# A change to a kernel

A Trainium2 kernel in raw Bass. Each change is traced through the code before it is run; then its result is given, and at the end why.

## The inputs

The reference program's inputs, by name, type and shape:

~~~text
x: int32 [8, 1024]
L0_tok_embed_table: float32 [256, 128]
L0_tok_conv_w: float32 [128, 8, 2]
L0_tok_proj_w: float32 [64, 128]
L0_tok_proj_b: float32 [64]
L0_attn_W_ih_0: float32 [256, 64]
L0_attn_W_hh_0: float32 [256, 256]
L0_attn_b_ih_0: float32 [256]
L0_attn_b_hh_0: float32 [256]
L0_attn_W_ih_1: float32 [256, 256]
L0_attn_W_hh_1: float32 [256, 256]
L0_attn_b_ih_1: float32 [256]
L0_attn_b_hh_1: float32 [256]
L0_attn_fc_w: float32 [64, 256]
L0_attn_fc_b: float32 [64]
L0_ffn_attention_mask: float32 [8, 1, 1, 1024]
L0_ffn_wr: float32 [64, 1]
L0_ffn_br: float32 [1]
L0_ffn_w1: float32 [64, 256]
L0_ffn_b1: float32 [256]
L0_ffn_w2: float32 [256, 64]
L0_ffn_b2: float32 [64]
L1_attn_Wk1: float32 [64, 64]
L1_attn_bk1: float32 [64]
L1_attn_Wk2: float32 [64, 64]
L1_attn_bk2: float32 [64]
L1_attn_Wq1: float32 [64, 64]
L1_attn_bq1: float32 [64]
L1_attn_Wq2: float32 [64, 64]
L1_attn_bq2: float32 [64]
L1_attn_Wv: float32 [64, 64]
L1_attn_bv: float32 [64]
L1_attn_ln_w: float32 [64]
L1_attn_ln_b: float32 [64]
L1_attn_Wo: float32 [64, 64]
L1_attn_bo: float32 [64]
L1_ffn_Wg: float32 [64, 8]
L1_ffn_bg: float32 [8]
L1_ffn_bias: float32 [8]
L1_ffn_W1: float32 [8, 64, 128]
L1_ffn_b1: float32 [8, 128]
L1_ffn_W2: float32 [8, 128, 64]
L1_ffn_b2: float32 [8, 64]
~~~

## The kernel

This version passes the check below. Parts that the changes do not touch are left out, as marked.

~~~python
from contextlib import ExitStack
import numpy as np
import concourse.bass as bass
from concourse import mybir
ALU = mybir.AluOpType
ACT = mybir.ActivationFunctionType
F32 = mybir.dt.float32
F16 = mybir.dt.float16
BF16 = mybir.dt.bfloat16
I32 = mybir.dt.int32
AX = mybir.AxisListType
P = 128
KEEP = 511
B, T = 8, 1024
D = 64
H = 256
KH = H // P
# ... lines 18 to 20 left out
NE, HE = 8, 128
U = 4
RINGS = (128, 256)
LATE = U + 1
OFF = 2 * U + 2
EPS = 1e-5
MAGIC = 1.5 * 2.0 ** 23
W_FF1, W_KQ1, W_V, W_G, W_E1, W_WR, W_END = W_AT = 0, 256, 384, 448, 456, 1480, 1481
S_L0, S_L1, S_FC, S_TAB, S_PROJ, S_FF1, S_KQ1, S_V, S_G, S_E1, S_WR, S_END = range(12)
OPEN = 1
UNIT = 128
# ... lines 32 to 37 left out
        self.cur, self.xc, self.sq, self.nrm = (sb(f"{name}_{i}", [P, n, D]) for i in ("cur", "xc", "sq", "nrm"))
        self.xs = sb(f"{name}_xs", [P, n, 2, D], F16)
        self.stat = sb(f"{name}_stat", [P, 5, n])
    def each(self, i):
        return self.stat[:, i, :].unsqueeze(2).to_broadcast([P, self.n, D])
class Signals:
    def __init__(self, sem, name):
        (self.begun, self.summed, self.centred, self.squared, self.variance, self.rstd, self.normal, self.high,
         self.split, self.turned, self.copied) = (sem(f"{name}_{n}") for n in (
             "begun", "summed", "centred", "squared", "variance", "rstd", "normal", "high", "split", "turned", "copied"))
class Chain:
    def __init__(self, eng, sem):
        self.eng, self.sem, self.base, self.n, self.i, self.per = eng, sem, 0, 0, None, 0
    def __call__(self, ins):
        ins.then_inc(self.sem, 1)
        self.n += 1
        at = self.base + self.n
        self.eng.wait_ge(self.sem, at if self.i is None else self.i * self.per + at)
# ... lines 56 to 60 left out
def build(nc, a, out, kept):
    with ExitStack() as ctx:
        def sb(name, shape, dt=F32):
            return ctx.enter_context(nc.sbuf_tensor(name, shape, dt))
        def sem(name):
            return ctx.enter_context(nc.semaphore(name))
        banks = [ctx.enter_context(nc.psum_tensor(f"bank{2 * i}{2 * i + 1}", [P, 1024], F32)) for i in range(4)]
        bank = [banks[i // 2][:, i % 2 * 512:i % 2 * 512 + 512] for i in range(8)]
# ... lines 69 to 75 left out
        xt = sb("xt", [P, B * T], F16)
# ... lines 77 to 79 left out
        eye16 = sb("eye16", [P, P], F16)
# ... lines 81 to 89 left out
        bias = sb("bias", [P, 2 * H + 2 * D], BF16)
# ... lines 91 to 94 left out
        inv = sb("inv", [P, S_END])
        stat = sb("stat", [P, 8, 8])
        fcb = sb("fcb", [P, D])
        nhalf = sb("nhalf", [P, TT])
# ... lines 99 to 106 left out
        s_mxt, s_mxd, s_mxa = (sem(f"largest_weights_{n}") for n in ("turned", "diagonal", "spread"))
# ... lines 108 to 121 left out
        s_nrm = sem("normalised")
        s_xc, s_sq, s_var, s_rstd, s_xh, s_xs, s_tr, s_xt = (
# ... lines 124 to 137 left out
            sem(n) for n in ("router_ready", "router_turned", "router_copied", "router_spread", "router_kept",
                             "enough_above", "digit_counted"))
        s_thr, s_thr_all, s_above, s_rank8 = (
            sem(n) for n in ("threshold", "threshold_spread", "above_ready", "places_counted"))
        s_kq, s_kqg, s_ph, s_th, s_thr_r, s_v, s_vr = (
            sem(n) for n in ("kq_hidden", "kq_gelu", "kq_phase", "kq_tanh", "phase_kept", "values_summed", "values_kept"))
# ... lines 144 to 150 stand in the diff
                                                            "att_row_added"))
        s_gt, s_lg, s_rank, s_lm, s_ex, s_wgt, s_wgt_t, s_wgt_c, s_wgt_out, s_wgt_rows = (
            sem(n) for n in ("gates_summed", "gates_biased", "gates_compared", "gates_shifted", "gates_exp",
                             "weights_ready_for_turn", "weights_turned", "weights_copied", "weights_in_dram",
                             "weight_rows_loaded"))
        s_wide_row = [sem(f"weights_of_expert{e}_loaded") for e in range(NE)]
# ... lines 157 to 159 left out
        opened = (*s_hi, *s_lo, s_tr, s_xt, s_xs)
# ... lines 161 to 164 left out
        wkq2 = sb("wkq2", [P, P])
# ... lines 166 to 181 left out
        def tmp(name, shape, dt=F32):
            return ph.enter_context(nc.sbuf_tensor(name, shape, dt))
# ... lines 184 to 229 left out
        def spread(x):
            return x.unsqueeze(2).to_broadcast([P, TT, D])
        def rows(x):
            return x.unsqueeze(1).to_broadcast([P, TT, D])
        def tokens(x):
            return x.rearrange("p (t d) -> p t d", t=TT)
        def norm_high(act, n, k):
            act.wait_ge(s_nrm, n + 1)
            act.wait_ge(s_tr, OPEN + k)
            act.activation(xs[:, :, 0, :], nrm[:, :, :], ACT.Copy).then_inc(s_xh, 1)
        def norm_low(dve, k):
            dve.wait_ge(s_xh, k + 1)
            dve.tensor_tensor(xs[:, :, 1, :], nrm[:, :, :], xs[:, :, 0, :], ALU.subtract).then_inc(s_xs, 1)
        def norm_turn(pe, dst, k):
            pe.wait_ge(s_xs, OPEN + k + 1)
            pe.wait_ge(s_xt, OPEN + k)
# ... lines 246 to 248 left out
            mm.then_inc(s_tr, 1)
        def norm_copy(act, dst, src, k):
            act.wait_ge(s_tr, OPEN + k + 1)
            act.activation(dst, src.bitcast(F16)[:, 0:T], ACT.Copy).then_inc(s_xt, 1)
        def mean_of(dve, link, r, total):
            link(dve.reduce_sum(total, r.cur[:, :, :], AX.X))
        def centre(dve, r, g, total):
            dve.scalar_tensor_tensor(r.xc[:, :, :], total.unsqueeze(2).to_broadcast([P, r.n, D]), -1.0 / D,
                                     r.cur[:, :, :], ALU.mult, ALU.add).then_inc(g.centred, 1)
        def square(act, r, g, k):
            act.wait_ge(g.centred, k + 1)
            act.activation(r.sq[:, :, :], r.xc[:, :, :], ACT.Square, scale=D ** -0.5).then_inc(g.squared, 1)
        def variance(dve, r, g, k):
            dve.wait_ge(g.squared, k + 1)
            dve.reduce_sum(r.stat[:, 2, :], r.sq[:, :, :], AX.X).then_inc(g.variance, 1)
        def root(pool, link, r, g, k):
            pool.wait_ge(g.variance, k + 1)
            link(pool.tensor_scalar(r.stat[:, 3, :], r.stat[:, 2, :], EPS, None, ALU.add))
            pool.tensor_tensor(r.stat[:, 4, :], r.stat[:, 3, :], nhalf[:, 0:r.n], ALU.pow).then_inc(g.rstd, 1)
        def scale(dve, r, g, k):
            dve.wait_ge(g.rstd, k + 1)
            dve.tensor_tensor(r.nrm[:, :, :], r.xc[:, :, :], r.each(4), ALU.mult).then_inc(g.normal, 1)
        def high_of(act, r, g, k, turned):
            act.wait_ge(g.normal, k + 1)
            if turned:
                act.wait_ge(g.turned, turned)
            act.activation(r.xs[:, :, 0, :], r.nrm[:, :, :], ACT.Copy).then_inc(g.high, 1)
        def low_of(dve, r, g, k):
            dve.wait_ge(g.high, k + 1)
            dve.tensor_tensor(r.xs[:, :, 1, :], r.nrm[:, :, :], r.xs[:, :, 0, :], ALU.subtract).then_inc(g.split, 1)
        def turn(pe, r, g, k, dst):
# ... lines 280 to 283 left out
            mm.then_inc(g.turned, 1)
        def turned_to(act, g, k, dst, src, n):
            act.wait_ge(g.turned, k + 1)
            act.activation(dst, src.rearrange("p (b t) -> p b t", b=n), ACT.Copy).then_inc(g.copied, 1)
# ... lines 288 to 311 left out
        def prepare_tensor(pe, m, o):
            if not 0 <= m < SUBS:
                return
            if o in CONV:
# ... lines 316 to 323 left out
                mm = pe.matmul(P_CONV[:, b * P:(b + 1) * P], tab[part][:, v, tap, :],
                               onehot[:, m % 2, v, b, tap:tap + P], start=(n == 0), stop=(n == 7),
                               skip_group_check=True)
# ... lines 327 to 337 left out
            elif o == 41:
                turn_one(pe, prep_room, 1, P_TURN).then_inc(prep.turned, 1)
        def project(pe, own, x, b, c):
            part, w = ((0, 0), (0, 1), (1, 0))[c]
            return pe.matmul(own[:, b * D:(b + 1) * D], x[part], wproj16[w][:, :], start=(c == 0), stop=(c == 2),
                             skip_group_check=True)
# ... lines 344 to 356 left out
        def prepare_vector(dve, link, m, o):
# ... lines 358 to 365 left out
            elif o == 27:
                dve.wait_ge(s_proj, m + 3)
                dve.scalar_tensor_tensor(r.cur[:, :, :], pair(P_PROJ), inv_proj[:, :], rows_of(bproj[:, :], 2),
                                         ALU.mult, ALU.add).then_inc(prep.begun, 1)
            elif o == 28:
                dve.wait_ge(prep.begun, m + 1)
                dve.reduce_sum(r.stat[:, 0, :], r.cur[:, :, :], AX.X).then_inc(prep.summed, 1)
# ... lines 373 to 385 left out
        def output_tensor(pe, m, o):
# ... lines 387 to 390 left out
            if o in turns:
                if o == turns[0]:
                    pe.wait_ge(s_lo[1], OPEN + (j + 1) * UNIT)
# ... lines 394 to 400 left out
            elif o == 77:
                turn_one(pe, done_room, 1, O_TURN).then_inc(done.turned, 1)
# ... lines 403 to 407 left out
        def output(pe, own, q, j, b, n):
            at = j * UNIT % RINGS[1]
# ... lines 410 to 412 left out
        def route(pe, j, b):
            at = b * TT + j
# ... lines 415 to 428 left out
        def output_vector(dve, link, m, o):
# ... lines 430 to 434 left out
            if o == 64:
                dve.wait_ge(s_fc, m + 1)
                dve.scalar_tensor_tensor(r.cur[:, :, :], pair(O_SUM), inv[:, S_FC:S_FC + 1], own, ALU.mult,
                                         ALU.add).then_inc(done.begun, 1)
# ... lines 439 to 466 left out
        def scales(dve, link, a, z, k):
# ... lines 468 to 471 left out
            dve.tensor_scalar(inv[:, a:z], M_ALL[:, 0:n], 2.0 ** -13, None, ALU.mult).then_inc(s_prep, 1)
        wide_at = (0, 256, 384, 448, 456, 712, 968, 1224, 1480, 1481)
        def wide_most(dve, link, c):
# ... lines 475 to 483 left out
            elif c == 9:
                dve.wait_ge(s_widest, 9)
                dve.tensor_reduce(most[:, 4:5], most[:, 4:8], AX.X, ALU.max).then_inc(s_widest, 1)
# ... lines 487 to 489 left out
        def wide_weights(dve, link, c):
            at = wide_at
# ... lines 492 to 513 left out
        def add(pe, own, w, h, steps):
# ... lines 515 to 519 left out
        def rec_tensor(pe, g):
            def low(layer, s):
                if 0 <= s < T:
                    pe.wait_ge(s_lo[layer], OPEN + s)
                    at = (s - 1) % RINGS[layer]
                    add(pe, sums(layer, s // U)[:, :, s % U, :], whh_hi[layer], h[layer],
                        lambda h, k: h[:, k, at, 1, :]).then_inc(s_sum[layer], 1)
                elif s == T and layer == 0:
                    pe.wait_ge(s_lo[layer], OPEN + T)
            def high(layer, s):
                if 0 <= s < T:
                    pe.wait_ge(s_hi[layer], OPEN + s)
                    at = (s - 1) % RINGS[layer]
                    add(pe, sums(layer, s // U)[:, :, s % U, :], whh_hi[layer], h[layer],
                        lambda h, k: h[:, k, at, 0, :]).then_inc(s_part[layer], 1)
                elif s == T:
                    pe.wait_ge(s_hi[layer], OPEN + T)
# ... lines 537 to 577 left out
        def before0(pe, n, i):
            m, part = i // 3, i % 3
            own = sums(0, n)[:, m, :, :]
            if part == 0:
                pe.matmul(own, bias[:, m * P:(m + 1) * P], ones[:, 0:U * B], start=(m == 0), stop=False,
                          skip_group_check=True)
# ... lines 584 to 588 left out
        def before1(pe, n, i):
            at = n * U % RINGS[0]
            m = i % 2
            own = sums(1, n)[:, m, :, :]
            if i < 2:
# ... lines 594 to 596 left out
                pe.matmul(own, bias[:, H + m * P:H + (m + 1) * P], ones[:, 0:U * B], start=(m == 0), stop=False,
                          skip_group_check=True)
# ... lines 599 to 603 left out
        def rec_scalar(act, g, scale):
            for part in (1, 0):
                for layer in range(2):
# ... lines 607 to 610 left out
                    if part:
                        act.wait_ge(s_sum[layer], s + 1)
                        act.activation(h_f[layer][:, s % 2, :, :], own, ACT.Tanh,
                                       scale=scale[layer]).then_inc(s_h[layer], 1)
                    else:
# ... lines 616 to 618 left out
                        act.activation(h[layer][:, :, s % RINGS[layer], 0, :], own, ACT.Tanh,
                                       scale=scale[layer]).then_inc(s_hi[layer], 1)
# ... lines 621 to 658 left out
        def rec_pool(pool, link, g):
# ... lines 660 to 662 left out
            if k == 2 and o == 24:
                pool.wait_ge(s_prep, 4)
                own = bias[0:ROWS, B_V:B_V + D]
                pool.tensor_tensor(own, own, scl[0:ROWS, S_V:S_V + 1].to_broadcast([ROWS, D]), ALU.mult).then_inc(s_wide, 1)
# ... lines 667 to 698 left out
        rph = hi_space.bitcast(F32)
        vv = xr[:, :, :].rearrange("p b t -> p (b t)").bitcast(F32).rearrange("p (n d) -> p n d", d=D)
        yw = tmp("yw", [P, NT, D + 1])
        weigh = tmp("weigh", [P, NT])
        xc2 = tmp("xc2", [P, 2, TT, D + 1])
        nrmw = tmp("nrmw", [P, TT, D + 1])
        xc, nrm = xc2[:, 0, :, 0:D], nrmw[:, :, 0:D]
        sq = tmp("sq", [P, TT, D])
        tmp8 = tmp("tmp8", [P, TT, D + 1])
        xs = tmp("xs", [P, TT, 2, D], F16)
        whole = tmp("whole", [P, T])
        ntb, nsq = tmp("ntb", [P, 512]), tmp("nsq", [P, 512])
        gel = tmp("gel", [P, 2, KH, 512])
# ... lines 712 to 727 left out
        sm = gel[:, :, :, :].rearrange("p a b (t k) -> p a (b t) k", k=P)
# ... lines 729 to 733 left out
        gr = gel[:, :, :, :].rearrange("p e h t -> p e (h t)")
        weighted = gp[:, :, :, :].rearrange("p e h t -> p e (h t)")
        gst = tmp("gst", [P, 3, TT])
        wide = rph.rearrange("p (e t) -> p e t", e=NE)
        weight_rows = whole[0:NE, :]
        slots = NE * B
        by_seq = lambda x: x.rearrange("p (b t) -> p b t", b=B)
        unit_at = lambda u, i: (u % 4 * 2 + i, u // 4)
        kept_at = lambda u: yw[:, u % 4 * 2 * TT:(u % 4 + 1) * 2 * TT, :].rearrange("p (s h i) d -> p h i s d", s=2, h=2)[
            :, u // 4, :, :, :]
        turned_sums = banks[3][:, :].rearrange("p (i x) -> p i x", x=256)[:, :, 0:2 * (D + 1)].rearrange(
            "p i (h d) -> p i h d", h=2)
# ... lines 746 to 751 stand in the diff
            def some_ids(sp, m):
                j, b0 = place(m + 4)
                sp.dma_start(ids[:, m % 4, :, :],
                             a["x"][b0:b0 + 2, j * UNIT - 1:(j + 1) * UNIT].partition_broadcast(P)).then_inc(
                                 s_ids[m % 4], 16)
# ... lines 757 to 765 left out
            def weights_spread(x):
                sp.wait_ge(s_wgt_c, x + 1)
                sp.dma_start(kept[x].rearrange("e (t p) -> (e t) p", p=P), wturned[:, :]).then_inc(s_wgt_out, 16)
# ... lines 769 to 771 left out
                for e in range(NE):
                    if x:
                        sp.wait_ge(s_gp, NE * (x - 1) + e + 1)
                    sp.dma_start(wide[:, e, :], kept[x, e].partition_broadcast(P)).then_inc(s_wide_row[e], 16)
                    if e == 0:
                        if x:
                            sp.wait_ge(s_b2, x)
                        sp.dma_start(weight_rows, kept[x]).then_inc(s_wgt_rows, 16)
# ... lines 780 to 791 left out
        def _(pool):
            for i, s in enumerate(opened):
                pool.memset(start[0:1, i:i + 1], 0.0).then_inc(s, OPEN)
            pool.memset(nhalf[:, :], -0.5).then_inc(s_pinit, 1)
# ... lines 796 to 798 left out
            pool.memset(bias[:, :], 0.0).then_inc(s_pinit, 1)
            pool.memset(onehot0[:, :, :, 0:1], 0.0).then_inc(s_pinit, 1)
            pool.memset(stat[:, 5, 7:8], 0.0).then_inc(s_pinit, 1)
# ... lines 802 to 804 left out
            def split_rows(a, z):
                for part in range(3):
                    link(pool.tensor_copy(bpart[0:ROWS, a:z], bsum[0:ROWS, a:z]))
                    link(pool.tensor_copy(bias[32 * part:32 * part + 1, a:z], bpart[32 * part:32 * part + 1, a:z]))
                    if part < 2:
                        link(pool.tensor_tensor(bsum[0:ROWS, a:z], bsum[0:ROWS, a:z], bpart[0:ROWS, a:z], ALU.subtract))
            def scale_rows(l):
                own = bias[0:ROWS, l * H:(l + 1) * H]
                pool.tensor_tensor(own, own, scl[0:ROWS, l:l + 1].to_broadcast([ROWS, H]), ALU.mult).then_inc(s_bias, 1)
            pool.wait_ge(s_w[5], 16 * len(loads[5]))
            for l in range(2):
                link(pool.tensor_tensor(bsum[0:ROWS, l * H:(l + 1) * H], brec[0:ROWS, 2 * l, :],
                                        brec[0:ROWS, 2 * l + 1, :], ALU.add))
# ... lines 818 to 822 left out
            for i, r in enumerate(halves_of):
# ... lines 824 to 826 left out
            scale_rows(1)
            recurrence(pool, lambda e, g: rec_pool(e, link, g))
            for i, r in enumerate(halves_of):
                root(pool, link, r, done, SUBS + i)
            pool.wait_ge(done.copied, SUBS + 2)
# ... lines 832 to 839 stand in the diff
                pool.wait_ge(s_sd, b + 1)
                pool.tensor_tensor(stat[:, 7, :], stat[:, 6, :], nhalf[:, :], ALU.pow).then_inc(s_rs, 1)
            def third_rstd(x):
                pool.wait_ge(s_var, B + x + 1)
                link(pool.tensor_scalar(stat[:, 3, :], stat[:, 2, :], EPS, None, ALU.add))
                pool.tensor_tensor(stat[:, 4, :], stat[:, 3, :], nhalf[:, :], ALU.pow).then_inc(s_rstd, 1)
# ... lines 846 to 862 left out
        def _(act):
            def table(function):
                act.activation(warm[:, :], nhalf[:, 0:1], function).then_inc(act_chain, 1)
# ... lines 866 to 887 left out
            unscale = {i: load_scale(i) for i in (S_FF1, S_KQ1, S_V, S_E1)}
            act.wait_ge(s_w[6], 16 * len(loads[6]))
            def ff_gelu(b, m):
# ... lines 891 to 893 left out
                act.activation((gel, gp)[b % 2][:, :, m, :], banks[m][:, :].rearrange("p (h t) -> p h t", h=2),
                               ACT.Gelu_apprx_tanh, bias=column(FF_B1 + m), scale=unscale[S_FF1]).then_inc(s_g, 1)
            def ff_sum(b):
# ... lines 897 to 899 left out
                act.activation(yt[:, :], bank[4][:, :], ACT.Identity, bias=column(FF_B2)).then_inc(s_yc, 1)
            def ff_kept(b):
                act.wait_ge(s_yt, b + 1)
                act.activation(kept_at(b), turned_sums, ACT.Copy).then_inc(s_ytr, 1)
            def second_square(b):
                act.wait_ge(s_xc, b + 1)
                if b:
                    act.wait_ge(s_var, b)
                act.activation(sq[:, :, :], xc2[:, b % 2, :, 0:D], ACT.Square, scale=D ** -0.5).then_inc(s_sq, 1)
            def second_high(b):
# ... lines 910 to 920 stand in the diff
                    if b:
# ... lines 922 to 936 stand in the diff
            act.activation(wt[0:NT, :], bank[4][0:NT, 0:P], ACT.Copy).then_inc(s_wtc, 1)
            ff_gelu(1, 0)
            ff_gelu(1, 1)
            act.wait_ge(s_enough, 1)
            act.activation(wall, banks[3][:, :], ACT.Copy).then_inc(s_kept, 1)
# ... lines 942 to 948 left out
            for b in (B - 3,):
# ... lines 950 to 952 left out
                second_square(0)
# ... lines 954 to 956 left out
            second_square(1)
            ff_gelu(B - 1, 1)
            second_high(0)
            ff_kept(B - 2)
            table(ACT.Gelu)
            ff_sum(B - 1)
            second_square(2)
# ... lines 964 to 985 stand in the diff
                if b >= 2:
                    act.wait_ge(s_s, 2 * b - 2)
                act.activation(phk[0:D, b % 2, :], rabs[0:D, b % 2, :], ACT.Sin, bias=col[0:D, QUARTER:QUARTER + 1],
                               scale=col[0:D, BACK:BACK + 1])
            def key_sines(b):
                act.wait_ge(s_thr_r, b + 1)
                act.activation(phk[D:P, b % 2, :], rph[0:D, b * T:(b + 1) * T], ACT.Sin,
                               scale=col[0:D, TURN:TURN + 1]).then_inc(s_phk, 1)
            def query_phasors(b):
                if b >= 2:
                    act.wait_ge(s_att, b - 1)
                act.activation(phq[0:D, b % 2, :], rabs[D:P, b % 2, :], ACT.Sin, bias=col[D:P, QUARTER:QUARTER + 1],
                               scale=col[D:P, BACK:BACK + 1])
                act.activation(phq[D:P, b % 2, :], rph[D:P, b * T:(b + 1) * T], ACT.Sin,
                               scale=col[D:P, TURN:TURN + 1]).then_inc(s_phi, 1)
            def keys_kept(b):
                for half in range(2):
# ... lines 1003 to 1005 left out
                    act.activation(kt[:, half * 4:half * 4 + 4, :].rearrange("p t k -> p (t k)"),
                                   bank[half][:, :], ACT.Copy).then_inc(s_kt, 1)
            def attention_kept(b):
# ... lines 1009 to 1011 left out
                act.activation(ntb[:, :], bank[5][:, :], ACT.Identity, scale=column(LN_W)).then_inc(s_rt, 1)
                act.activation(nsq[:, :], bank[5][:, :], ACT.Square).then_inc(s_rt, 1)
            act.wait_ge(s_row_b, 1)
            act.activation(cwb[:, :], bank[6][:, D:2 * D], ACT.Copy).then_inc(s_row_k, 1)
# ... lines 1016 to 1021 left out
            def third_square(x):
                act.wait_ge(s_xc, B + x + 1)
                act.activation(sq[:, :, :], xc[:, :, :], ACT.Square, scale=D ** -0.5).then_inc(s_sq, 1)
# ... lines 1025 to 1031 left out
            def weights_copy(x, src):
# ... lines 1033 to 1035 left out
                act.activation(wturned[:, :], src, ACT.Copy).then_inc(s_wgt_c, 1)
            def relu(n):
# ... lines 1038 to 1040 left out
                act.activation(gr[:, n % 2, :], banks[n % 2 * 2][:, :], ACT.Relu, bias=ebias[:, n % NE:n % NE + 1],
                               scale=unscale[S_E1]).then_inc(s_r, 1)
            def sum_copy(b):
# ... lines 1044 to 1046 left out
                act.activation(yt[:, :], bank[2], ACT.Copy).then_inc(s_moec, 1)
# ... lines 1048 to 1093 left out
        def _(pe):
# ... lines 1095 to 1101 left out
            for v in range(2):
                for tap in range(2):
                    mm = pe.matmul(bank[0][:, (v * 2 + tap) * P:(v * 2 + tap + 1) * P],
                                   embt[:, v * P:(v + 1) * P], wconv[:, tap, :], start=True, stop=True,
                                   skip_group_check=True)
# ... lines 1107 to 1137 left out
            pe.wait_ge(s_lo[1], OPEN + T)
# ... lines 1139 to 1158 left out
            def row_bias(bnk, at):
                pe.matmul(bnk[:, :].rearrange("p (t d) -> p t d", d=D), ones[:, :],
                          bias[:, at:at + D].unsqueeze(1).to_broadcast([P, TT, D]), start=True, stop=False,
                          skip_group_check=True)
# ... lines 1163 to 1177 left out
            def ff_turned(b):
# ... lines 1179 to 1183 left out
                for i in range(4):
                    mm = pe.matmul(banks[3][:, i * 256:i * 256 + 2 * (D + 1)], yt[:, i * P:(i + 1) * P], cmat[:, :],
                                   start=True, stop=True, skip_group_check=True)
                mm.then_inc(s_yt, 1)
            def count_digit(i):
                pe.wait_ge(s_enough, i + 1)
                pe.matmul(bank[5][:, 0:1], groupb[:, :], enough, start=True, stop=True,
                          skip_group_check=True).then_inc(s_digit, 1)
            def spread_threshold():
                pe.wait_ge(s_thr, 1)
                pe.matmul(bank[5][:, 8:8 + B], ones32[:, :], thr8, start=True, stop=True,
                          skip_group_check=True).then_inc(s_thr_all, 1)
            def count_places():
                own = bank[5][:, 128:192].rearrange("p (b t) -> p b t", t=TT)
                pe.wait_ge(s_above, 1)
                pe.matmul(bank[5][:, 128:192], trixb[:, :], equal, start=True, stop=False, skip_group_check=True)
                for s in range(1, TT):
                    pe.matmul(own[:, :, s:TT], ones[:, :], by_seq(equal)[:, :, 0:TT - s], start=False, stop=False,
                              skip_group_check=True)
                for t in range(TT):
                    mm = pe.matmul(own, ones[:, :], by_seq(above)[:, :, t:t + 1].to_broadcast([P, B, TT]), start=False,
                                   stop=(t == TT - 1), skip_group_check=True)
                mm.then_inc(s_rank8, 1)
            def second_turn(b):
# ... lines 1208 to 1217 stand in the diff
            def kq_values(b):
# ... lines 1219 to 1230 stand in the diff
            def stream(own, count):
                for _ in range(count):
                    pe.matmul(own[:, :], wx[0][:, W_FF1:W_FF1 + P], xt[:, 0:512], start=True, stop=True, skip_group_check=True)
            for i, r in enumerate(halves_of):
                stream(bank[6], 3 - i)
                turn(pe, r, done, SUBS + i, bank[5 + i].bitcast(F16))
# ... lines 1237 to 1247 left out
            for t in range(TT):
                mm = pe.matmul(banks[3][:, t * P:(t + 1) * P],
                               candidate[:, t, :, :].rearrange("p b c -> p (b c)"), wt[0:NT, :], start=True,
                               stop=True, skip_group_check=True)
            mm.then_inc(s_wall, 1)
            begun, begun_second, summed, prepared, turned = range(5)
            digits = {(0, summed): 0, (1, begun_second): 1, (1, turned): 2, (2, summed): 3, (3, begun): 4,
                      (3, prepared): 5, (4, begun_second): 6, (4, turned): 7}
# ... lines 1256 to 1258 left out
            for b in range(B):
# ... lines 1260 to 1269 left out
                digit_at(b, summed)
                if 0 < b < B - 1:
                    ff_hidden(b + 1, 1)
                elif b == B - 1:
                    second_turn(0)
# ... lines 1275 to 1300 stand in the diff
            def keys(b):
                pe.wait_ge(s_phk, b + 1)
                for half in range(2):
                    if b:
                        pe.wait_ge(s_kt, b * 2 + half - 1)
# ... lines 1306 to 1309 left out
            def scores(b):
                pe.wait_ge(s_phi, b + 1)
                for half in range(2):
                    if b:
                        pe.wait_ge(s_sm, b * 2 + half - 1)
                    for i in range(4):
                        t = half * 4 + i
                        mm = pe.matmul(bank[2 + half][:, i * P:(i + 1) * P], phk[:, b % 2, t * P:(t + 1) * P],
                                       phq[:, b % 2, t * P:(t + 1) * P], start=True, stop=True, skip_group_check=True)
                    mm.then_inc(s_s, 1)
            def memory(b):
# ... lines 1321 to 1323 left out
                for t in range(TT - 1):
                    mm = pe.matmul(bank[4][:, t * D:(t + 1) * D], kt[:, t, :], values(b, t), start=True, stop=True,
                                   skip_group_check=True)
                mm.then_inc(s_st, 1)
            def read(b):
# ... lines 1329 to 1332 left out
                for i in range(TT // 2):
                    own = [bank[5][h * D:(h + 1) * D, i * P:(i + 1) * P] for h in range(2)]
                    for h in range(2):
                        t = 2 * i + h
                        mm = pe.matmul(own[h], values(b, t), sm[:, b % 2, t, :], start=True, stop=(t == 0),
                                       skip_group_check=True)
                    for h in range(2):
                        t = 2 * i + h
                        if t:
                            mm = pe.matmul(own[h], mem[:, t, :], phq[:, b % 2, t * P:(t + 1) * P], start=False,
                                           stop=True, skip_group_check=True)
                mm.then_inc(s_att, 1)
            def project_out(b):
# ... lines 1346 to 1348 left out
                for i in range(4):
                    mm = pe.matmul(bank[7][:, i * P:(i + 1) * P], ntb[:, i * P:(i + 1) * P], wobd[:, :],
                                   start=True, stop=True, skip_group_check=True)
                pe.wait_ge(s_rt, 2 * b + 2)
                for i in range(4):
                    mm = pe.matmul(bank[6][:, 2 * i:2 * i + 2], nsq[:, i * P:(i + 1) * P], halves_one[:, :],
# ... lines 1355 to 1360 stand in the diff
            keys(0)
            scores(0)
            memory(0)
            pe.wait_ge(s_row_k, 1)
            def gates(x, dst):
                pe.wait_ge(s_xt, OPEN + B + x + 1)
# ... lines 1367 to 1372 left out
            def hidden(n):
# ... lines 1374 to 1381 left out
                if e == 0:
                    pe.wait_ge(s_xt, OPEN + B + b + 1)
                for half in range(2):
                    mm = on_norm(banks[n % 2 * 2][:, half * 512:half * 512 + 512], W_E1 + e * HE, HE, b, half)
                mm.then_inc(s_hid, 1)
            def second(n):
                b, e = divmod(n, NE)
                if e == 0:
# ... lines 1390 to 1394 left out
                    for half in range(2):
                        mm = pe.matmul(bank[2][half * D:(half + 1) * D, :], eb2[0:NE, :],
                                       weight_rows[:, half * 512:(half + 1) * 512], start=True, stop=False,
                                       skip_group_check=True)
# ... lines 1399 to 1413 left out
            for b in range(B):
# ... lines 1415 to 1432 left out
                if b == 4:
                    pe.wait_ge(s_xt, OPEN + B + 1)
# ... lines 1435 to 1458 left out
        def _(dve):
# ... lines 1460 to 1496 left out
            dve.tensor_tensor(stat[:, 5, 1:2], stat[:, 0, 6:7], stat[:, 0, 7:8], ALU.max).then_inc(s_mx, 1)
# ... lines 1498 to 1504 left out
            dve.scalar_tensor_tensor(own, stat[0:ROWS, 7, 4:5].to_broadcast([ROWS, D]), -1.0 / D, own, ALU.mult,
                                     ALU.add).then_inc(s_bvc, 1)
# ... lines 1507 to 1541 left out
            dve.tensor_scalar(wr[:, :], O_WR, inv[:, S_WR:S_WR + 1], column(WR_B), ALU.mult, ALU.add).then_inc(s_wr, 1)
# ... lines 1543 to 1546 left out
            for r in range(8):
# ... lines 1548 to 1553 left out
                link(dve.tensor_scalar(junk, wall if r else banks[3][:, :], cand.bitcast(F32), 0.0, ALU.is_ge, ALU.add, accum_out=cnt))
# ... lines 1555 to 1573 left out
            link(dve.scalar_tensor_tensor(equal_w, bank[5][:, 128:192], KEEP - 0.5, equal_w, ALU.is_lt, ALU.mult))
            link(dve.tensor_tensor(weigh[:, :], equal_w, above_w, ALU.add))
            def second_in(b):
                dve.wait_ge(s_ytr, 5 + b // 2)
                link(dve.tensor_tensor(tmp8[:, :, :], yw[:, span(b), :],
                                       weigh[:, span(b)].unsqueeze(2).to_broadcast([P, TT, D + 1]), ALU.mult))
# ... lines 1580 to 1589 stand in the diff
            def rounded(b):
                own = rph[:, b * T:(b + 1) * T]
                dve.wait_ge(s_th, 2 * b + 2)
# ... lines 1593 to 1606 stand in the diff
                dve.wait_ge(s_thr_r, b + 1)
                dve.tensor_scalar(rabs[:, b % 2, :].bitcast(I32), rph[:, b * T:(b + 1) * T].bitcast(I32), 0x7FFFFFFF, None,
                                  ALU.bitwise_and).then_inc(s_abs, 1)
            def masked(b):
                if b >= 2:
                    dve.wait_ge(s_att, b - 1)
# ... lines 1613 to 1617 left out
            def memory(b):
# ... lines 1619 to 1622 left out
                for t in range(2, TT):
                    ins = dve.tensor_tensor(mem[:, t, :], mem[:, t - 1, :], bank[4][:, (t - 1) * D:t * D], ALU.add)
# ... lines 1625 to 1627 left out
            def variance_of(b):
                dve.wait_ge(s_wo, b + 1)
                dve.scalar_tensor_tensor(stat[:, 6, :], bank[6][:, 0:TT], 1.0 / D, posr[:, :], ALU.mult,
                                         ALU.add).then_inc(s_sd, 1)
            def add_out(b):
                own, part = res[:, span(b), 0:D], tmp8[:, :, 0:D]
                link(dve.tensor_tensor(own, own, rows(cwb[:, :]), ALU.add))
                dve.wait_ge(s_rs, b + 1)
                dve.tensor_tensor(part, tokens(bank[7][:, :]), spread(stat[:, 7, :]), ALU.mult).then_inc(s_wor, 1)
                dve.wait_ge(s_wor, b + 1)
                link(dve.tensor_tensor(own, own, part, ALU.add))
            dve.tensor_scalar(lnb[:, :], ones32[:, :], column(LN_B), None, ALU.mult).then_inc(s_lnb, 1)
# ... lines 1640 to 1642 left out
            def third_centre(x):
                dve.wait_ge(s_nrm, B + x)
                dve.scalar_tensor_tensor(xc[:, :, :], spread(stat[:, 0, :]), -1.0 / D, res[:, span(x), 0:D], ALU.mult,
                                         ALU.add).then_inc(s_xc, 1)
# ... lines 1647 to 1650 left out
            def third_variance(x):
                dve.wait_ge(s_sq, B + x + 1)
                dve.reduce_sum(stat[:, 2, :], sq[:, :, :], AX.X).then_inc(s_var, 1)
            def third_scale(x):
                dve.wait_ge(s_rstd, B + x + 1)
                dve.wait_ge(s_xs, OPEN + B + x)
                dve.tensor_tensor(nrm[:, :, :], xc[:, :, :], spread(stat[:, 4, :]), ALU.mult).then_inc(s_nrm, 1)
            def third_low(x):
                norm_low(dve, B + x)
            def gate_logits(x, src):
# ... lines 1661 to 1663 left out
                dve.scalar_tensor_tensor(lg[:, :, :], src.rearrange("p (t e) -> p t e", t=TT), inv[:, S_G:S_G + 1],
                                         gate_bias[:, 0:NE].unsqueeze(1).to_broadcast([P, TT, NE]), ALU.mult,
                                         ALU.add).then_inc(s_lg, 1)
# ... lines 1667 to 1738 left out
            def add_experts(b):
                dve.wait_ge(s_moet, b + 1)
                own = res[:, span(b), 0:D].rearrange("p (h i) d -> p h i d", h=2)
                dve.tensor_tensor(own, halves(bank[7]), own, ALU.add).then_inc(s_fin, 1)
# ... lines 1743 to 1775 left out
def lay_out(inp):
# ... lines 1777 to 1797 left out
    wkq2, wobd = z(P, P), z(P, P)
# ... lines 1799 to 1809 left out
    for half in range(2):
# ... lines 1811 to 1839 left out
def kernel(**inputs):
# ... lines 1841 to 1847 left out
    kept = nc.dram_tensor("weights_kept", (B, NE, T), F32, kind="Internal").ap()
# ... lines 1849 to 1851 left out
~~~

## The check

Each version is built for the chip and then run in the instruction-level simulator with its race detector on. The run must end, and the outputs must be finite and agree with the reference within bounds. A version can fail by a data race, a semaphore race, a deadlock, NaN or inf, wrong values, a read of memory that it has not written, or a refusal by the build. The simulator fills memory that was never written with NaN and refuses most reads of bytes that still belong to an earlier tile.

## Change 1, to the kernel above

~~~diff
--- before.py
+++ after.py
@@ -144,7 +144,6 @@
         s_abs, s_phk, s_phi, s_s, s_sm, s_k, s_kt, s_st, s_mem, s_att, s_rt = (
             sem(n) for n in ("phases_absolute", "key_phasors", "phasors", "scores", "scores_masked", "keys_turned",
                              "keys_copied", "memory_added", "memory_summed", "attention_summed", "attention_kept"))
-        s_half, s_half_kept = sem("last_half_turned"), sem("last_half_kept")
         s_row_b, s_row_k, s_bvc = sem("norm_row_spread"), sem("norm_row_kept"), sem("value_bias_centred")
         s_lnb = sem("norm_bias_spread")
         s_wo, s_sd, s_rs, s_wor, s_wadd = (sem(n) for n in ("att_projected", "att_variance", "att_rstd", "att_scaled",
@@ -746,6 +745,8 @@
         FF_B1, KQ_B1, KQ_B2, LN_W, LN_B, QUARTER, WR_B, GRID, FF_B2, TURN, BACK = 0, 2, 3, 4, 5, 6, 7, 8, 9, 10, 11
         column = lambda i: col[:, i:i + 1]
         span = lambda b: bass.ds(b * TT, TT)
+        rstd_row = lambda b, i: stat[:, ((2, 3, 4), (0, 1, 5))[b % 2][i], :]
+        phase_bank = lambda b: banks[1 + b % 2 * 2]
         block = ctx.enter_context(nc.Block())
         @block.sync
         def _(sp):
@@ -832,8 +833,8 @@
             pool.memset(nrmw[:, :, D:D + 1], 0.0).then_inc(s_fcb, 1)
             def second_rstd(b):
                 pool.wait_ge(s_var, b + 1)
-                link(pool.tensor_scalar(stat[:, 3, :], stat[:, 2, :], EPS, None, ALU.add))
-                pool.tensor_tensor(stat[:, 4, :], stat[:, 3, :], nhalf[:, :], ALU.pow).then_inc(s_rstd, 1)
+                link(pool.tensor_scalar(rstd_row(b, 1), rstd_row(b, 0), EPS, None, ALU.add))
+                pool.tensor_tensor(rstd_row(b, 2), rstd_row(b, 1), nhalf[:, :], ALU.pow).then_inc(s_rstd, 1)
             for b in range(B):
                 second_rstd(b)
             def read_rstd(b):
@@ -910,11 +911,6 @@
                 norm_high(act, b, b)
             def second_copy(b):
                 norm_copy(act, xt[:, b * T:(b + 1) * T], bank[5], b)
-            def last_copy():
-                for half, (turned, kept) in enumerate(((s_half, s_half_kept), (s_tr, s_xt))):
-                    act.wait_ge(turned, 1 if half == 0 else OPEN + B)
-                    at = (B - 1) * T + half * 512
-                    act.activation(xt[:, at:at + 512], bank[5 + half].bitcast(F16)[:, 0:512], ACT.Copy).then_inc(kept, 1)
             def phase_gelu(b):
                 for half in range(2):
                     act.wait_ge(s_kq, b * 2 + half + 1)
@@ -922,15 +918,10 @@
                         act.wait_ge(s_ph, b * 2 + half - 1)
                     act.activation(gel[:, half, 0, :], bank[half][:, :], ACT.Gelu, bias=column(KQ_B1),
                                    scale=unscale[S_KQ1]).then_inc(s_kqg, 1)
-            def phase_values(b):
-                act.wait_ge(s_v, b + 1)
-                act.activation(vv[:, span(b), :], tokens(bank[4][:, :]), ACT.Identity,
-                               scale=unscale[S_V]).then_inc(s_vr, 1)
             def phase_tanh(b):
-                for half in range(2):
-                    act.wait_ge(s_ph, b * 2 + half + 1)
-                    act.activation(rph[:, b * T + half * 512:b * T + half * 512 + 512], bank[2 + half][:, :], ACT.Tanh,
-                                   bias=column(KQ_B2)).then_inc(s_th, 1)
+                act.wait_ge(s_ph, b * 2 + 2)
+                act.activation(rph[:, b * T:(b + 1) * T], phase_bank(b)[:, :], ACT.Tanh,
+                               bias=column(KQ_B2)).then_inc(s_th, 2)
             halves_scalar(act, done, SUBS, xt_by[:, :, T - UNIT:T], (bank[5], bank[6]), SUBS, lambda: ff_gelu(0, 0))
             ff_gelu(0, 1)
             act.wait_ge(s_wt, 1)
@@ -964,22 +955,17 @@
             second_copy(0)
             ff_kept(B - 1)
             second_high(1)
-            for b in range(B):
-                if 1 < b < B - 1:
-                    second_square(b + 1)
-                if b:
-                    phase_gelu(b - 1)
-                    if b > 1:
-                        second_high(b)
-                    phase_values(b - 1)
-                    phase_tanh(b - 1)
-                    if b < B - 1:
-                        second_copy(b)
-                    else:
-                        last_copy()
+            for b in range(1, B):
+                phase_gelu(b - 1)
+                if b > 1:
+                    second_high(b)
+                    phase_tanh(b - 2)
+                second_copy(b)
+                if b + 2 < B:
+                    second_square(b + 2)
             phase_gelu(B - 1)
+            phase_tanh(B - 2)
             phase_tanh(B - 1)
-            phase_values(B - 1)
             table(ACT.Sin)
             def key_cosines(b):
                 act.wait_ge(s_abs, b + 1)
@@ -1208,10 +1194,7 @@
                 norm_turn(pe, bank[5], b)
             def kq_hidden(b):
                 for half in range(2):
-                    if b == B - 1 and half == 0:
-                        pe.wait_ge(s_half_kept, 1)
-                    else:
-                        pe.wait_ge(s_xt, OPEN + b + 1)
+                    pe.wait_ge(s_xt, OPEN + b + 1)
                     if b:
                         pe.wait_ge(s_kqg, b * 2 + half - 1)
                     on_norm(bank[half][:, :], W_KQ1, P, b, half).then_inc(s_kq, 1)
@@ -1219,12 +1202,12 @@
                 if b:
                     pe.wait_ge(s_vr, b)
                 on_norm_tokens(bank[4], W_V, D, b, B_V).then_inc(s_v, 1)
-            def kq_second(b):
-                for half in range(2):
-                    pe.wait_ge(s_kqg, b * 2 + half + 1)
-                    if b:
-                        pe.wait_ge(s_th, b * 2 + half - 1)
-                    pe.matmul(bank[2 + half][:, :], wkq2[:, :], gel[:, half, 0, :], start=True, stop=True).then_inc(s_ph, 1)
+            def kq_second(b, half):
+                pe.wait_ge(s_kqg, b * 2 + half + 1)
+                if b > 1:
+                    pe.wait_ge(s_th, b * 2 - 2)
+                pe.matmul(phase_bank(b)[:, half * 512:(half + 1) * 512], wkq2[:, :], gel[:, half, 0, :], start=True,
+                          stop=True, skip_group_check=True).then_inc(s_ph, 1)
             pe.wait_ge(s_big, 1)
             for m in range(KH):
                 ff_hidden(0, m)
@@ -1275,26 +1258,15 @@
                 digit_at(b, prepared)
                 ff_turned(b)
                 digit_at(b, turned)
-            def last_turn():
-                pe.wait_ge(s_xs, OPEN + B)
-                pe.wait_ge(s_xt, OPEN + B - 1)
-                for half, signal in enumerate((s_half, s_tr)):
-                    for t in range(4):
-                        mm = pe.transpose(bank[5 + half].bitcast(F16)[:, t * P:(t + 1) * P],
-                                          xs[:, half * 4 + t, :, :].rearrange("p a d -> p (a d)"), eye16[:, :])
-                    mm.then_inc(signal, 1)
             for b in range(B):
                 kq_hidden(b)
-                if b == B - 1:
-                    kq_second(b)
+                if b < B - 1:
                     kq_values(b)
-                else:
-                    kq_values(b)
-                    kq_second(b)
-                if b + 2 < B:
+                kq_second(b, 0)
+                if 0 < b + 1 < B:
                     second_turn(b + 1)
-                elif b + 1 < B:
-                    last_turn()
+                kq_second(b, 1)
+            kq_values(B - 1)
             pe.wait_ge(s_vr, B)
             def values(b, t):
                 return vv[:, b * TT + t, :]
@@ -1355,6 +1327,7 @@
                                    start=True, stop=True, skip_group_check=True)
                 mm.then_inc(s_wo, 1)
             pe.wait_ge(s_lnb, 1)
+            pe.wait_ge(s_th, 2 * B)
             pe.matmul(bank[6][:, D:2 * D], ones[:, :], bias[:, B_O:B_O + D], start=True, stop=False, skip_group_check=True)
             pe.matmul(bank[6][:, D:2 * D], lnb[0:D, :], wobd[0:D, 0:D], start=False, stop=True,
                       skip_group_check=True).then_inc(s_row_b, 1)
@@ -1580,10 +1553,12 @@
                 dve.tensor_tensor(xc2[:, b % 2, :, :], tmp8[:, :, :], res[:, span(b), :], ALU.add).then_inc(s_xc, 1)
             def second_variance(b):
                 dve.wait_ge(s_sq, b + 1)
-                dve.reduce_sum(stat[:, 2, :], sq[:, :, :], AX.X).then_inc(s_var, 1)
+                dve.reduce_sum(rstd_row(b, 0), sq[:, :, :], AX.X).then_inc(s_var, 1)
             def second_out(b):
                 dve.wait_ge(s_rstd, b + 1)
-                dve.tensor_tensor(nrm[:, :, :], xc2[:, b % 2, :, 0:D], spread(stat[:, 4, :]), ALU.mult).then_inc(s_nrm, 1)
+                if b:
+                    dve.wait_ge(s_xs, OPEN + b)
+                dve.tensor_tensor(nrm[:, :, :], xc2[:, b % 2, :, 0:D], spread(rstd_row(b, 2)), ALU.mult).then_inc(s_nrm, 1)
                 dve.wait_ge(s_nrm, b + 1)
                 dve.tensor_tensor(res[:, span(b), :], xc2[:, b % 2, :, :], nrmw[:, :, :], ALU.add)
                 norm_low(dve, b)
@@ -1593,14 +1568,22 @@
                 link(dve.tensor_scalar(whole[:, :], own, column(GRID), column(GRID), ALU.add, ALU.subtract))
                 dve.tensor_tensor(own, own, whole[:, :], ALU.subtract).then_inc(s_thr_r, 1)
             dve.wait_ge(s_fcb, 1)
+            def values_kept(b):
+                dve.wait_ge(s_v, b + 1)
+                dve.tensor_scalar(vv[:, span(b), :], tokens(bank[4][:, :]), inv[:, S_V:S_V + 1], None,
+                                  ALU.mult).then_inc(s_vr, 1)
             second_in(0)
             second_variance(0)
+            second_in(1)
             for b in range(B):
                 if b + 1 < B:
-                    second_in(b + 1)
+                    second_variance(b + 1)
                 second_out(b)
-                if b + 1 < B:
-                    second_variance(b + 1)
+                if b + 2 < B:
+                    second_in(b + 2)
+                if b:
+                    values_kept(b - 1)
+            values_kept(B - 1)
             def absolute(b):
                 if b >= 2:
                     dve.wait_ge(s_phi, b - 1)
~~~

### Trace

**Step 1, the hunks in order.**
- `s_half`, `s_half_kept` are removed.
- `rstd_row` uses `stat` rows 2,3,4 for even b and 0,1,5 for odd b. `phase_bank` is `banks[1]` (banks 2,3) for even b and `banks[3]` (banks 6,7) for odd b.
- Pool: `second_rstd` uses the new rows.
- ACT: `last_copy` and `phase_values` go. `phase_tanh` becomes one [P,1024] instruction with `then_inc(s_th, 2)`. The batch loop is reordered.
- PE: `kq_hidden` always waits on `s_xt`. `kq_second(b, half)` writes `phase_bank(b)`. `last_turn` goes. The loop is reordered, and `s_th >= 2 * B` is added before the bank 6 row bias.
- DVE: new rows, an `s_xs` wait in `second_out`, `values_kept` (bank 4 to `vv`), reordered loop.

**Step 2, stat rows.** Does var(b+2) overwrite a row still in use? `second_out(b)` waits `s_rstd >= b + 1`, so Pool has read rows 0/1 of its triple before DVE issues var(b+2). Pool writes row index 2 for b+2 only after `s_var >= b + 3`, and that var follows out(b)'s nrm multiply, which was itself waited for by `dve.wait_ge(s_nrm, b + 1)`. For b=0 and 2: rows 2,3,4, safe. For b=1 and 3: rows 0,1,5, safe. The other printed uses of rows 0 and 5 are Pool's memset of `stat[:, 5, 7:8]` and the weight maxima, both before the search, and `third_centre`, after this phase. Users of rows 0, 1 and 5 in left-out lines cannot be checked.

**Step 3, xc2, sq, tmp8, nrm.** DVE runs in0, var0, in1, then (var1, out0, in2), (var2, out1, in3, keep0), ..., (var7, out6, keep5), (out7, keep6), keep7.
- in(b+2) writes `xc2[b%2]`. ACT's square(b) has finished, since var(b) waited `s_sq >= b + 1`. The last DVE reader is the unsignalled `res` add in out(b). Behind it come norm_low and the linked `tmp8` multiply, and the link waits for that multiply's completion. The VectorE queue is strict FIFO, so that multiply's completion covers the `res` add before it, and this write-after-read closes.
- `tmp8` is overwritten in in(b+2); its reader in in(b+1) raised `s_xc`, square(b+1) waited on that, and var(b+1) waited on the square.
- square(b+2) rewrites `sq` after `s_var >= b + 2`, so var(b+1) has read it.
- The Trainium skill's VectorE page warns that same-engine read-after-write needs a semaphore. out(b) reads `xc2` written in in(b): the chain `s_xc`, `s_sq`, `s_var`, `s_rstd` covers it.
- `nrm`: with var(b) now before out(b-1), `s_rstd` no longer orders low(b-1) before out(b). The added `s_xs >= OPEN + b` does. norm_low(b-1) itself followed `s_xh >= b`, so ACT's read is covered too.

**Step 4, ACT against DVE at the start.** ACT: square0, square1, ff_gelu(7,1), high0, ff_kept(6), ff_sum(7), square2, copy0, ff_kept(7), high1. var1 before out0 needs `s_sq` 2, from square1, which precedes high0. square1 needs in1 and var0: both issued. square2 needs in2 (`s_ytr` 6, and ff_kept(6) is seventh) and var1. in2 follows out0, whose low0 needs high0, earlier on ACT. No cycle.

**Step 5, first loop trips.** PE b=0: hidden0 (`s_xt` 2, from copy0), values0, second(0,0) after `s_kqg` 1, turn1, second(0,1). ACT b=1: gelu0, copy1, square3. turn1 needs `s_xs` 3 from low1: var2 has square2, and high1 is before the loop. copy1 gets `s_tr` 3. square3 needs in3 and var2, both ahead of keep0 on DVE. keep0 needs only values0. It closes.

**Step 6, middle trip, PE b=3.** hidden3 waits `s_xt` 5 (copy3, ACT b=3) and `s_kqg` 5,6 (gelu2, ACT b=3). values3 waits `s_vr` 3: keep2 is in DVE b=3, after out3, whose high3 is in ACT b=3 after gelu2; keep2 needs values2, already issued. second(3,0) waits `s_kqg` 7 (gelu3, ACT b=4) and `s_th` 4: tanh(0), tanh(1) give 4, and tanh1 is in ACT b=3. turn4 waits `s_xs` 6: high4 is in ACT b=4 after gelu3, and gelu3 needs only hidden3 plus `s_ph` 5,6 from second(2,·). var5 before out4 needs square5, ACT b=3. No circular wait.

**Step 7, last trip.** turn7 is in PE b=6 (`0 < 7 < 8`); copy7 in ACT b=7 gives `s_xt` 9. hidden7 waits for it, then second(7,0) waits `s_kqg` 15 and `s_th` 12 (tanh0..5, tanh5 in ACT b=7). After the loop, gelu7, tanh6 (`s_ph` 14), tanh7 (`s_ph` 16). values7 waits `s_vr` 7, keep6 in DVE b=7; keep7 raises 8 and meets `pe.wait_ge(s_vr, B)`. Squares 3..7 are issued at ACT b=1..5, each once.

**Step 8, is PSUM reused too early?** second(0) overwrites `banks[1]`: ff_gelu(7,1) precedes gelu0 in the ACT FIFO. second(1) overwrites `banks[3]`: ff_kept(7) precedes gelu1, and `s_kqg` 3 is its completion. The DVE count over `banks[3]` belongs to the search before `weigh`. For b>1, tanh(b-2) is waited for by `s_th >= 2b-2`. second(1)'s odd pair needs no such wait. At the end tanh7 reads banks 6,7 while the row bias would write bank 6; `pe.wait_ge(s_th, 2 * B)` orders it, and bank 7's projection comes later still. Bank 4 is read by DVE; values(b) waits `s_vr >= b`. Bank 5 now takes all eight fp16 transposes for b=7: 8*128*2 = 2048 bytes, one bank, and its previous copy is covered by `s_xt`.

**Step 9, gel and banks 0,1.** gelu(b) half waits `s_ph >= 2b+half-1`, which is exactly second(b-1, half). hidden(b) half waits the same count of `s_kqg`. The order half 0, turn, half 1 leaves counts unchanged.

**Step 10, operands.** `values_kept` reads fp32 PSUM, writes SBUF fp32, and scales by the [P,1] `inv` column: legal, one PSUM tensor. It computes the removed Identity's product, with `B_V` already in the sum. `inv` is DVE's own early result. `vv` aliases `xr`; PE's and ACT's earlier work is ordered through `s_v` and `s_xt`. The other users of `xr` are left out. The tanh spans two banks, as the passing `ff_gelu` does, within ScalarE's 4K PSUM free limit.

**Step 11, is `then_inc(s_th, 2)` accepted?** The Trainium skill's overview says compute semaphores increment by 1. Every printed compute increment equals 1, `OPEN` included. Whether the builder refuses 2 is not shown. The counts themselves fit: every waiter (`2b+2` in `rounded`, `2b-2`, `2B`) asks for an even value, and one engine alone raises it. This remains a real build risk without a printed refusal.

**Step 12, weighing.** No cycle, race or wrong count follows from the printed lines. The riskiest access is the write of `banks[3]` by odd batches; `s_th >= 2b-2` and `s_th >= 2 * B` close its reuse. Residual doubts are the increment of 2 and unseen uses of `stat` rows 0, 1, 5. The forecast is that the version passes; a build refusal is the next likeliest.

Verdict before the run: it passes the check (chance of passing: 77 in 100).

### Result

The version passed the check. It also gave the right result on a Trainium2 chip.

## Why change 1 passed

A near version failed with a data race:

~~~text
PsumBankConflict: PSUM bank conflict (core 0): PE WRITE(bank67) and the earlier Activation READ(bank67) both use PSUM bank 6, partitions 0-31, and nothing orders them: the earlier instruction is Activation instruction #4391 and engine PE is only synchronized with Activation instructions through #4389.
Prior Instruction I-9639 : ACT Activation out=[dt.float32@space_set+7168:[[16384, 128], [1, 1024]]] in=[dt.float32@bank67_set:[[1024, 128], [1, 1024]], dt.float32@col_set+3:[[16, 128], [1, 1]], 1, 0] func=ActivationFunctionType.Tanh  update:S[kq_tanh]+=2
[cut]
~~~

From that version to this one:

~~~diff
--- before.py
+++ after.py
@@ -1328,4 +1328,5 @@
                 mm.then_inc(s_wo, 1)
             pe.wait_ge(s_lnb, 1)
+            pe.wait_ge(s_th, 2 * B)
             pe.matmul(bank[6][:, D:2 * D], ones[:, :], bias[:, B_O:B_O + D], start=True, stop=False, skip_group_check=True)
             pe.matmul(bank[6][:, D:2 * D], lnb[0:D, :], wobd[0:D, 0:D], start=False, stop=True,
~~~

The easiest place to break is the handover of bank 6. Odd batches now put their phase sums in `banks[3]`, banks 6 and 7. Batch 7's Tanh is the last to read them, and PE then writes the row bias into `bank[6]`. In the near version PE waited on `s_th` only up to `b * 2 - 2` = 12, tanh 5. ACT runs gelu 7 (two halves), tanh 6, tanh 7. The message fits: PE is synchronized through #4389, likely the second gelu half, while the Tanh is #4391. Its output offset 7168 = 7 × 1024 marks batch 7.

`pe.wait_ge(s_th, 2 * B)` asks for 16, which only tanh 7 reaches.

Before the change, phases used banks 2 and 3. Bank 6's late reader, `last_copy`, was covered by `s_xt`, and `s_vr` came from ACT after tanh 7. Moving the values to `values_kept` on DVE removed that order too.

The deciding rule is the PSUM page's: two engines must not touch one bank and quadrant at once. The message names the pair. Bank reuse between batches closes with `s_th >= 2b - 2`, and the statistic rows with the alternating triples.

The trace in hindsight. The forecast was right. Step 8 decided it: it names tanh 7's read of banks 6 and 7 against the row bias and the line that orders them. Step 11's doubt is settled: the builder accepts `then_inc(s_th, 2)`, the message prints `+=2`, and the chip run gave the right result. Step 2 left users of `stat` rows 0, 1 and 5 open; step 10 left users of `xr` open and took the scale as equal though `load_scale` is not printed. The pass shows no fault there, but those lines stay unseen.

To carry over. When a change moves an intermediate to other PSUM banks or moves a copy to another engine, find the next writer of those banks after the loop and check that its semaphore count includes the last batch's reader, not the reader two batches earlier.
